# A change to a kernel

A Trainium2 kernel in raw Bass. Each change is traced through the code before it is run; then its result is given, and at the end why.

## The inputs

From the reference program:

~~~python
kernel_name = 'mk_adj_ffn_d1_adj_r2_760814'
_drawn_inputs = setup_inputs
def setup_inputs(seed: int=0):
    np.random.seed(seed)
    _w = jnp.asarray
    def _rec_inputs():
        import jax
        import jax.numpy as jnp
        _gk = jax.random.key(seed)
        x = -0.0002928 + 1 * jax.random.normal(jax.random.fold_in(_gk, 1), (32, 256, 128), jnp.float32)
        _a = jax.random.bernoulli(jax.random.fold_in(_gk, 2), 0.0078125, (256, 256))
        adj = _a.astype(jnp.int32)
        return (x, adj)
    x, adj = _rec_inputs()
    def _L0_gnn_setup():
        import jax, jax.numpy as jnp
        import numpy as np
        NEG_BIG = -9000000000000000.0
        key = jax.random.key(seed)
        k1, k2, k3, k4 = jax.random.split(key, 4)
        bs, N, Fin, Fout = (8, 1024, 128, 128)
        x = jax.random.normal(k1, (bs, N, Fin), dtype=jnp.float32)
        adj = jax.random.randint(k2, (N, N), 0, 2, dtype=jnp.int32)
        W = jax.random.normal(k3, (Fin, Fout), dtype=jnp.float32) * (1.414 / np.sqrt(Fin))
        a = jax.random.normal(k4, (2 * Fout, 1), dtype=jnp.float32) * 0.1
        return {'x': x, 'adj': adj, 'W': W, 'a': a}
    _L0_gnn_all = _L0_gnn_setup()
    _L0_gnn_in = {k: v for k, v in _L0_gnn_all.items() if k in ('W', 'a')}
    del _L0_gnn_all
    def _L0_ffn_setup():
        import jax, jax.numpy as jnp
        import numpy as np
        D_IN, D_HID, D_OUT = (128, 256, 128)
        N_EXPERTS, TOP_K = (64, 2)
        B, S = (8, 2048)
        key = jax.random.key(seed)
        ks = jax.random.split(key, 8)
        scale_in = 1.0 / np.sqrt(D_IN)
        scale_hid = 1.0 / np.sqrt(D_HID)
        return {'x': jax.random.normal(ks[0], (B, S, D_IN), dtype=jnp.float32), 'Wr': jax.random.uniform(ks[1], (D_IN, N_EXPERTS), jnp.float32, -scale_in, scale_in), 'br': jax.random.uniform(ks[2], (N_EXPERTS,), jnp.float32, -scale_in, scale_in), 'W1': jax.random.uniform(ks[3], (N_EXPERTS, D_IN, D_HID), jnp.float32, -scale_in, scale_in), 'b1': jax.random.uniform(ks[4], (N_EXPERTS, D_HID), jnp.float32, -scale_in, scale_in), 'W2': jax.random.uniform(ks[5], (N_EXPERTS, D_HID, D_OUT), jnp.float32, -scale_hid, scale_hid), 'b2': jax.random.uniform(ks[6], (N_EXPERTS, D_OUT), jnp.float32, -scale_hid, scale_hid)}
    _L0_ffn_all = _L0_ffn_setup()
    _L0_ffn_in = {k: v for k, v in _L0_ffn_all.items() if k in ('Wr', 'br', 'W1', 'b1', 'W2', 'b2')}
    del _L0_ffn_all
    return {'x': x, 'adj': adj, 'L0_gnn_W': _L0_gnn_in['W'], 'L0_gnn_a': _L0_gnn_in['a'], 'L0_ffn_Wr': _L0_ffn_in['Wr'], 'L0_ffn_br': _L0_ffn_in['br'], 'L0_ffn_W1': _L0_ffn_in['W1'], 'L0_ffn_b1': _L0_ffn_in['b1'], 'L0_ffn_W2': _L0_ffn_in['W2'], 'L0_ffn_b2': _L0_ffn_in['b2']}
def setup_inputs(seed=0):
    import zlib
    import numpy as np
    out = dict(_drawn_inputs(seed))
    spreads = {}
    factors = {'L0_ffn_b1': 4.989, 'L0_ffn_b2': 2.886}
    for name, (base, spread) in spreads.items():
        noise = np.random.default_rng([zlib.crc32(name.encode()), seed]).standard_normal(out[name].shape)
        drawn = base * np.exp(spread * noise) if base else spread * noise
        out[name] = jnp.asarray(drawn.astype(out[name].dtype))
    for name, factor in factors.items():
        out[name] = (out[name] * factor).astype(out[name].dtype)
    return out
~~~

## The kernel

This version passes the check below. Parts that the changes do not touch are left out, as marked.

~~~python
from contextlib import ExitStack
import concourse.bass as bass
import concourse.mybir as mybir
import numpy as np
F32, BF16, I32, U32 = mybir.dt.float32, mybir.dt.bfloat16, mybir.dt.int32, mybir.dt.uint32
ALU, ACT = mybir.AluOpType, mybir.ActivationFunctionType
P = 128
NG, NN, D = 32, 256, 128
T = NG * NN
NT = T // P
GT = NN // P
NE, HID, TOPK = 64, 256, 2
HC = HID // P
ROW = 132
# ... lines 15 to 17 left out
MID = NG // 2
TILES = TOPK * NT + NE
WB = HID + HC
EPS = 1e-5
ALPHA = 0.2
NEG_BIG = -9000000000000000.0
# ... lines 24 to 30 stand in the diff
UN = 8
TURNS = TILES // UN
NB = 4
CHUNKS = 8
def build(nc, x, adj, W, a, Wr, br, W1, b1, W2, b2, out):
    xs_a = nc.dram_tensor("early_rows", [NE * REG_A, ROW], F32, kind="Internal").ap()
    xs_b = nc.dram_tensor("late_rows", [NE * REG_B, ROW], F32, kind="Internal").ap()
    ys = nc.dram_tensor("expert_results", [TOPK * T, D], F32, kind="Internal").ap()
    x_v = x.rearrange("g (i p) d -> p (g i) d", p=P)
    out_v = out.rearrange("g (i p) d -> p (g i) d", p=P)
    ys_v = ys.rearrange("(k t p) d -> p k t d", k=TOPK, p=P)
# ... lines 42 to 44 left out
    with ctx:
        def sb(name, shape, dt=F32):
            return ctx.enter_context(nc.sbuf_tensor(name, shape, dt))
        def ps(name, shape, dt=F32):
            return ctx.enter_context(nc.psum_tensor(name, shape, dt))
        def sem(name):
            return ctx.enter_context(nc.semaphore(name))
        x_all = sb("x_all", [P, NT, D])
        w1b = sb("w1b", [P, NE, WB])
        w2 = sb("w2", [P, NE, HC, D])
        b2b = sb("b2b", [P, NE * D])
        used = [0]
        def early(*shape, dt=F32, parts=P):
            n = int(np.prod(shape)) * mybir.dt.size(dt) // 4
            v = b2b[0:parts, used[0]:used[0] + n]
            used[0] += n
# ... lines 61 to 65 left out
        xn = [early(GT, D) for _ in range(2)]
        xnT = [early(NN) for _ in range(2)]
        h = [early(GT, D + 1) for _ in range(2)]
        score = [early(GT, NN) for _ in range(2)]
# ... lines 70 to 78 stand in the diff
        a_sb = sb("a_sb", [P, 2])
        wa2 = sb("wa2", [P, 1])
        wa2b = early(P)
# ... lines 82 to 88 left out
        before = sb("before", [P, P], BF16)
        upto = early(P, dt=BF16)
        onesb = early(P, dt=BF16)
        ones1 = early(P, parts=1)
# ... lines 93 to 98 stand in the diff
        rstd = [sb(f"rstd{i}", [P, 2, GT]) for i in range(2)]
        negmax = [sb(f"negmax{i}", [P, GT]) for i in range(2)]
        den = [sb(f"den{i}", [P, GT]) for i in range(2)]
        rden = [sb(f"rden{i}", [P, GT]) for i in range(2)]
        nrden = [sb(f"nrden{i}", [P, GT]) for i in range(2)]
        shift = [sb(f"shift{i}", [P, GT]) for i in range(2)]
        top = [sb(f"top{i}", [P, GT, 8]) for i in range(2)]
        topi = [sb(f"topi{i}", [P, GT, 8], U32) for i in range(2)]
        topf = [sb(f"topf{i}", [P, GT, TOPK]) for i in range(2)]
        first = [early(GT, NE, dt=BF16) for _ in range(2)]
# ... lines 109 to 115 stand in the diff
        left_f = early(NE, parts=1)
        left_i = early(NE, dt=I32, parts=1)
        left_src = early(NE, dt=I32, parts=1)
# ... lines 119 to 121 left out
        n_i = sb("n_i", [NE, 2], I32)
        full_i = sb("full_i", [NE, 1], I32)
        rest_i = sb("rest_i", [NE, 1], I32)
# ... lines 125 to 127 left out
        late_i = sb("late_i", [NE, 1], I32)
# ... lines 129 to 140 left out
        tile_e = sb("tile_e", [1, TILES], I32)
        tile_r = sb("tile_r", [1, TILES], I32)
        xin = [rows[0][:, i // TOPK, i % TOPK, :] for i in range(NB)]
        yout = [rows[1][:, i // TOPK, i % TOPK, 0:D] for i in range(NB)]
        ydest = [dest[i // NB][:, i % NB:i % NB + 1] for i in range(UN)]
        xT = [wide[:, i * P:(i + 1) * P] for i in range(2)]
# ... lines 147 to 154 stand in the diff
        ps_z = bank[2][:, :].rearrange("p (i n) -> p i n", i=GT)
        ps_pT = bank[3][:, :].rearrange("p (i n) -> p i n", i=GT)
        ps_o = bank[4][:, 0:GT * D].rearrange("p (i d) -> p i d", i=GT)
        ps_rank = bank[5][:, 0:GT * NE].rearrange("p (i e) -> p i e", i=GT)
        ps_lg = bank[6][:, 0:GT * NE].rearrange("p (i e) -> p i e", i=GT)
        ps_x2T = bank[7][:, 0:NN]
        f_xT = [bank[0][:, 0:P], bank[1][:, 0:P]]
        f_h = [bank[2 + i][:, 0:HC * P].rearrange("p (c n) -> p c n", c=HC) for i in range(2)]
        f_y = [bank[4 + i][:, 0:D] for i in range(2)]
        x_in = [sem(f"x_in{i}") for i in range(len(X_FIRST))]
        small_in, adj_in, w1_in, w2_in, b2_in = (sem(s) for s in ("small_in", "adj_in", "w1_in", "w2_in", "b2_in"))
        pads_out = sem("pads_out")
        iota_done, consts, pad_done, mask_pre, mask_done = (
# ... lines 168 to 175 stand in the diff
        p_turned, pT_done, o_done, rden_done, shift_done, u_done, um_done, elu_done, x1_done = (
            sem(s) for s in ("p_turned", "pT_done", "o_done", "rden_done", "shift_done", "u_done", "um_done",
                             "elu_done", "x1_done"))
        xn2_done, xn2_turned, xn2T_done, lg_done = (
            sem(s) for s in ("xn2_done", "xn2_turned", "xn2T_done", "lg_done"))
        top_done, topi_done, topf_done, first_done, both_done, kept_done, rank_done, destf_done, dest_done = (
# ... lines 182 to 188 stand in the diff
        gate_sub, gate_exp, gate_add, gate_rec, gates = (
            sem(s) for s in ("gate_sub", "gate_exp", "gate_add", "gate_rec", "gates"))
        xin_in = [sem(f"xin_in{i}") for i in range(NB)]
        y_out = [sem(f"y_out{i}") for i in range(NB)]
        x_turned, xT_done, ydest_done, hid_ps, hid_done, y_ps, y_done = (
            [sem(f"{s}{i}") for i in range(NB)]
            for s in ("x_turned", "xT_done", "ydest_done", "hid_ps", "hid_done", "y_ps", "y_done"))
        wbuf_done = sem("wbuf_done")
        ys_in = [sem(f"ys_in{i}") for i in range(CHUNKS)]
        sum1_done, sum_done, out_done = sem("sum1_done"), sem("sum_done"), sem("out_done")
        def counts_of(engine, u, groups, by=1):
            return {d: held(engine, u * (by * UN // NB) + (1 + d) * by) for d in groups}
        def wait_tile(engine, sems, counts, k):
            count = counts[k // NB]
            if not isinstance(count, int) or count > 0:
                engine.wait_ge(sems[k % NB], count)
        def words_of(engine, words, most):
            _, regs = nc.values_load_multi_w_load_instructions(
                words, engines=(engine,), min_val=0, max_val=most,
                skip_runtime_bounds_check_because="the plan bounds each word that it writes")
            return regs
        def turns(engine, body):
            body(0, True, False)
            with engine.Fori(1, TURNS - 1, 1) as u:
                body(u, False, False)
            body(TURNS - 1, False, True)
        def word_of(engine, word, most):
            return nc.values_load(word, engines=(engine,), min_val=0, max_val=most,
# ... lines 217 to 220 left out
        def held(engine, count):
            return count if isinstance(count, int) else engine.to_reg(count)
        def live(n, lag):
            return not isinstance(n, int) or 0 <= n - lag < NG
        def kinds(n):
            of = [kind for kind, lag in enumerate((0, LAG_RESIDUAL)) if live(n, lag)]
            return slice(of[0], of[-1] + 1) if of else None
        def has(g, back):
            return not isinstance(g, int) or g >= back
        def steps(engine, body):
            def of_int(n):
                return {lag: n - lag + 1 for lag in range(LAG_ROUTE + 1)}
# ... lines 233 to 247 stand in the diff
        block = ctx.enter_context(nc.Block())
        @block.sync
        def _(sp):
            sp.dma_start(x_all[:, 0:4, :], x_v[:, 0:4, :]).then_inc(x_in[0], 16)
            with nc.allow_non_contiguous_dma(reason="256 words of a vector, laid on the partitions"):
                sp.dma_start(a_sb[:, :], a.rearrange("(t f) o -> f (t o)", t=2)).then_inc(small_in, 16)
            sp.dma_start(w_sb[:, 0:D], W).then_inc(small_in, 16)
            sp.dma_start(b1_sb, b1).then_inc(small_in, 16)
            sp.dma_start(x_all[:, 4:12, :], x_v[:, 4:12, :]).then_inc(x_in[1], 16)
            sp.dma_start(x_all[:, 12:NT, :], x_v[:, 12:NT, :]).then_inc(x_in[2], 16)
            sp.wait_ge(pad_done, 2)
            for pads in (pads_a, pads_b):
                sp.dma_start(pads, pad[:, None, :].to_broadcast([P, NE, ROW])).then_inc(pads_out, 16)
            for q in range(W_PARTS):
                e = slice(q * NE // W_PARTS, (q + 1) * NE // W_PARTS)
                sp.wait_ge(o_done, 2 * q + 1)
                sp.dma_start(w1b[:, e, 0:HID], W1[e].rearrange("e d n -> d e n")).then_inc(w1_in, 16)
                sp.wait_ge(o_done, 2 * q + 2)
                for c in range(HC):
                    sp.dma_start(w2[:, e, c, :], W2[e, c * P:(c + 1) * P, :].rearrange("e n d -> n e d"))\
# ... lines 268 to 275 stand in the diff
                  .then_inc(copied, 16)
            sp.wait_ge(o_done, NG)
            sp.wait_ge(lg_done, NG)
# ... lines 279 to 289 stand in the diff
                for k in range(UN):
                    r = row[k]
                    sp.wait_ge(table, 2)
                    wait_tile(sp, ydest_done, counts, k - NB)
                    with sp.If(r < NE * REG_A):
                        sp.dma_start(xin[k % NB], xs_a[bass.ds(within(r, 0, NE * REG_A - P), P), :])\
                          .then_inc(xin_in[k % NB], 16)
                    with sp.Else():
                        sp.dma_start(xin[k % NB], xs_b[bass.ds(within(r - NE * REG_A, 0, NE * REG_B - P), P), :])\
# ... lines 299 to 303 left out
            res = w1b[:, :, :].rearrange("p e w -> p (e w)")[:, 0:TOPK * NT * D]\
                .rearrange("p (k t d) -> p k t d", k=TOPK, t=NT)
            for c in range(CHUNKS):
                t = slice(c * NT // CHUNKS, (c + 1) * NT // CHUNKS)
                for k in range(TOPK):
                    sp.dma_start(res[:, k, t, :], ys_v[:, k, t, :]).then_inc(ys_in[c], 16)
            for c in range(CHUNKS):
                t = slice(c * NT // CHUNKS, (c + 1) * NT // CHUNKS)
                sp.wait_ge(sum_done, (c + 1) * NT // CHUNKS)
                sp.dma_start(out_v[:, t, :], x_all[:, t, :]).then_inc(out_done, 16)
            sp.wait_ge(out_done, 16 * CHUNKS)
        @block.gpsimd
        def _(pool):
# ... lines 317 to 323 left out
            pool.iota(pad[:, D:ROW].bitcast(I32), pattern=[[0, ROW - D]], base=TOPK * T,
                      channel_multiplier=0).then_inc(pad_done, 1)
            pool.memset(half, -0.5).then_inc(iota_done, 1)
# ... lines 327 to 333 stand in the diff
            pool.wait_ge(iota_done, 5)
# ... lines 335 to 353 stand in the diff
                        for k in range(TOPK):
                            pool.indirect_dma_start(
                                out=xs_b if late_half else xs_a, out_offset=bass.IndirectOffsetOnAxis(
                                    ap=dest[q][:, TOPK * i + k:TOPK * i + k + 1], axis=0),
                                in_=rows[q][:, i, k, :], in_offset=None,
                            ).then_inc(scattered[q], 16)
            steps(pool, body)
            def scatter(counts, k):
                pool.wait_ge(setup, 1)
                wait_tile(pool, y_done, counts, k)
                pool.indirect_dma_start(
                    out=ys, out_offset=bass.IndirectOffsetOnAxis(ap=ydest[k], axis=0),
                    in_=yout[k % NB], in_offset=None, bounds_check=TOPK * T - 1, oob_is_err=False,
                ).then_inc(y_out[k % NB], 16)
            with pool.Fori(0, TURNS, 1) as u:
# ... lines 369 to 372 left out
        def _(act):
            for i in range(GT):
                act.dma_start(adj_sb[:, i], adj[i * P:(i + 1) * P, :].rearrange("p (b n) -> p b n", b=2))\
# ... lines 376 to 378 left out
            def body(n, p, late_half, done):
                if live(n, LAG_ROUTE):
                    act.wait_ge(xn2_turned, done[LAG_ROUTE])
                    nc.scalar.copy(xn2T[(p + LAG_ROUTE) % 2], ps_x2T).then_inc(xn2T_done, 1)
                if live(n, LAG_ATTEND):
                    q = (p + LAG_ATTEND) % 2
                    act.wait_ge(score_done, done[LAG_ATTEND])
                    for i in range(GT):
                        ins = nc.scalar.activation(score[q][:, i, :], score[q][:, i, :], ACT.Exp,
                                                   bias=negmax[q][:, i:i + 1], scale=-1.0,
                                                   accum_out=den[q][:, i:i + 1])
                    ins.then_inc(prob_done, 1)
                if live(n, LAG_PROJECT):
                    act.wait_ge(xn_turned, done[LAG_PROJECT])
                    nc.scalar.copy(xnT[(p + LAG_PROJECT) % 2], ps_xT).then_inc(xnT_done, 1)
                if live(n, LAG_ATTEND):
                    act.wait_ge(p_turned, done[LAG_ATTEND])
                    nc.scalar.copy(pT[(p + LAG_ATTEND) % 2], ps_pT).then_inc(pT_done, 1)
                if live(n, LAG_PROJECT):
                    act.wait_ge(h_ps_done, done[LAG_PROJECT])
                    nc.scalar.copy(h[(p + LAG_PROJECT) % 2], ps_h).then_inc(h_done, 1)
                if live(n, LAG_PROJECT):
# ... lines 401 to 403 left out
                    for i in range(GT):
                        ins = nc.scalar.activation(score[q][:, i, :], ps_z[:, i, :], ACT.Relu,
                                                   bias=h[q][:, i, D:D + 1], scale=(1 - ALPHA) / ALPHA)
                    ins.then_inc(relu_done, 1)
                if live(n, LAG_ATTEND):
                    q = (p + LAG_ATTEND) % 2
                    act.wait_ge(o_done, done[LAG_ATTEND])
                    act.wait_ge(rden_done, done[LAG_ATTEND])
                    for i in range(GT):
# ... lines 413 to 430 stand in the diff
            def turn(u, first, last):
                counts = counts_of(act, u, (0, 1))
                for k in range(UN):
                    q = k % 2
                    wait_tile(act, hid_ps, counts, k)
                    for c in range(HC):
                        ins = nc.scalar.activation(hT[q][:, c, :], f_h[q][:, c, :], ACT.Relu,
                                                   bias=wbuf[q][:, HID + c:HID + c + 1])
# ... lines 439 to 441 left out
        def _(dve):
# ... lines 443 to 450 left out
            nc.vector.memset(pad[:, 0:D], 0.0).then_inc(pad_done, 1)
            dve.wait_ge(adj_in, 16 * GT)
            edge = score[0].rearrange("p i (b n) -> p i b n", b=2)
            for i in range(GT):
                ins = nc.vector.tensor_scalar(edge[:, i], adj_sb[:, i], 0.0, -1.0, ALU.is_gt, ALU.add)
            ins.then_inc(mask_pre, 1)
            dve.wait_ge(mask_pre, 1)
            nc.vector.tensor_scalar(mask[:, :, :], score[0], -NEG_BIG, None, ALU.mult).then_inc(mask_done, 1)
            dve.wait_ge(wT_ps, 1)
            nc.vector.tensor_copy(wT, ps_xT[:, 0:D]).then_inc(wT_sb, 1)
            dve.wait_ge(wa_ps, 1)
            nc.vector.tensor_scalar(w_sb[:, D:D + 1], ps_xT[:, D:D + 1], 1 - ALPHA, None, ALU.mult)\
                .then_inc(wa_sb, 1)
# ... lines 464 to 469 stand in the diff
                    wait_apart(dve, relu_done, done[LAG_ATTEND])
                    for i in range(GT):
                        ins = nc.vector.tensor_tensor_reduce(
                            out=score[q][:, i, :], in0=ps_z[:, i, :], in1=score[q][:, i, :],
# ... lines 474 to 484 stand in the diff
                    for i in range(GT):
                        ins = nc.vector.scalar_tensor_tensor(
                            out=elu[q][:, i, :], in0=ps_o[:, i, :], scalar=nrden[q][:, i:i + 1],
                            in1=elu[q][:, i, :], op0=ALU.mult, op1=ALU.min)
                    ins.then_inc(elu_done, 1)
                if live(n, LAG_RESIDUAL):
                    dve.wait_ge(elu_done, done[LAG_RESIDUAL])
                    xg = x_all[:, bass.ds(g * GT, GT), :]
                    nc.vector.tensor_tensor(xg, xg, elu[q], ALU.subtract).then_inc(x1_done, 1)
                if live(n, LAG_ROUTE):
                    q = (p + LAG_ROUTE) % 2
                    wait_apart(dve, lg_done, done[LAG_ROUTE])
                    for i in range(GT):
                        ins_top = nc.vector.max(top[q][:, i, :], ps_lg[:, i, :])
                    ins_top.then_inc(top_done, 1)
# ... lines 500 to 518 stand in the diff
                    dve.wait_ge(topi_done, done[LAG_ROUTE])
                    nc.vector.tensor_copy(topf[q][:, :, :], topi[q][:, :, 0:TOPK]).then_inc(topf_done, 1)
                if live(n, LAG_ATTEND):
                    r = (p + LAG_ATTEND) % 2
                    dve.wait_ge(prob_done, done[LAG_ATTEND])
                    nc.vector.reciprocal(rden[r][:, :], den[r][:, :]).then_inc(rden_done, 1)
                if live(n, LAG_ROUTE):
                    dve.wait_ge(topf_done, done[LAG_ROUTE])
                    for i in range(GT):
                        ins = nc.vector.tensor_scalar(first[q][:, i, :], col[:, 0:NE], topf[q][:, i, 0:1],
                                                      None, ALU.is_equal)
                    ins.then_inc(first_done, 1)
                if live(n, LAG_ATTEND):
                    dve.wait_ge(rden_done, done[LAG_ATTEND])
                    nc.vector.tensor_scalar(nrden[r][:, :], rden[r][:, :], -1.0, None, ALU.mult)
                if live(n, LAG_ROUTE):
                    dve.wait_ge(first_done, done[LAG_ROUTE])
                    for i in range(GT):
                        ins = nc.vector.scalar_tensor_tensor(
                            out=both[q][:, i, :], in0=col[:, 0:NE], scalar=topf[q][:, i, 1:2],
                            in1=first[q][:, i, :], op0=ALU.is_equal, op1=ALU.add)
                    ins.then_inc(both_done, 1)
# ... lines 541 to 546 stand in the diff
                    dve.wait_ge(rank_done, done[LAG_ROUTE])
                    for i in range(GT):
                        for k in range(TOPK):
                            j = TOPK * i + k
                            ins = nc.vector.scalar_tensor_tensor(
                                out=junk[:, j, :], in0=col[:, 0:NE], scalar=topf[q][:, i, k:k + 1],
                                in1=ps_rank[:, i, :], op0=ALU.is_equal, op1=ALU.mult,
                                accum_out=destf[q][:, j:j + 1])
# ... lines 555 to 576 stand in the diff
                nc.vector.tensor_copy(ends[:, 0, :], ps_rank[:, 0, :]).then_inc(ends_done, 1)
                dve.wait_ge(ends_done, 1)
                nc.vector.tensor_tensor(left_f, ends[0:1, 0, :], starts_a[:, 0:NE], ALU.subtract)\
# ... lines 580 to 586 left out
                nc.vector.scalar_tensor_tensor(out=left_src, in0=left_i, scalar=float(-P),
                                               in1=starts_a[:, 0:NE], op0=ALU.add, op1=ALU.add)\
                    .then_inc(left_done, 1)
            dve.wait_ge(b1_ps, 1)
# ... lines 591 to 596 stand in the diff
                made[0] += 1
                ins.then_inc(plan, 1)
# ... lines 599 to 601 left out
            step(nc.vector.tensor_scalar(start_col[:, 0:1], part[0:NE, :], float(REG_A), float(PAD_A),
                                         ALU.mult, ALU.add))
            step(nc.vector.tensor_scalar(start_col[:, 1:2], part[0:NE, :], float(REG_B), float(PAD_B),
                                         ALU.mult, ALU.add))
            dve.wait_ge(endT_done, 1)
            step(nc.vector.tensor_copy(end_col[:, :], bank[0][0:NE, 0:P + 1:P]))
            step(nc.vector.tensor_tensor(n_f[:, :], end_col[:, :], start_col[:, :], ALU.subtract))
# ... lines 609 to 613 left out
            step(nc.vector.scalar_tensor_tensor(out=late_f[:, :], in0=n_f[:, 1:2], scalar=float(P - 1),
                                                in1=rest[:, :], op0=ALU.add, op1=ALU.add))
# ... lines 616 to 618 left out
            step(nc.vector.tensor_tensor(ntb[:, :], full[:, :], late[:, :], ALU.add))
# ... lines 620 to 640 left out
            assert (plan_tiles, made[0]) == (PLAN_TILES, PLAN_ROWS)
            dve.wait_ge(table_ps, 1)
            nc.vector.tensor_copy(tile_e[:, :], bank[1][0:1, 0:TILES]).then_inc(table, 1)
            nc.vector.tensor_scalar(tile_r[:, :], bank[1][0:1, 256:256 + TILES], float(P), None, ALU.mult)\
                .then_inc(table, 1)
            dve.wait_ge(kept_done, NG)
            nc.vector.tensor_tensor(gate_s[:, :], top_all[:, :, 1], top_all[:, :, 0], ALU.subtract)\
# ... lines 648 to 650 left out
            def weights(e, k):
                nc.vector.tensor_copy(wbuf[k % 2], w1b[:, bass.ds(e, 1), :]).then_inc(wbuf_done, 1)
            def turned(counts, k):
                wait_tile(dve, x_turned, counts, k)
                nc.vector.tensor_copy(xT[k % 2], f_xT[k % 2]).then_inc(xT_done[k % NB], 1)
                nc.vector.tensor_copy(ydest[k % UN], xin[k % NB][:, D:D + 1].bitcast(U32))\
# ... lines 657 to 662 left out
            nc.vector.tensor_scalar(gate_s[:, :], gate_e[:, :], 1.0, None, ALU.add).then_inc(gate_add, 1)
            dve.wait_ge(gate_add, 1)
# ... lines 665 to 671 stand in the diff
                e = words_of(mybir.EngineType.DVE, tile_e[0:1, bass.ds(u * UN, UN if last else UN + 2)], NE - 1)
                for k in range(UN):
                    if not last or k + 2 < UN:
                        dve.wait_ge(setup, 1)
# ... lines 676 to 678 left out
                    dve.wait_ge(setup, 1)
                    wait_tile(dve, y_out, dma_counts, k - NB)
                    wait_tile(dve, y_ps, counts, k)
                    nc.vector.tensor_tensor(yout[k % NB], f_y[k % 2],
                                            b2b[:, bass.ds(e[k] * D, D)], ALU.add).then_inc(y_done[k % NB], 1)
# ... lines 684 to 687 left out
            for c in range(CHUNKS):
                dve.wait_ge(ys_in[c], 16 * TOPK)
                for t in range(c * per, (c + 1) * per):
                    nc.vector.scalar_tensor_tensor(
                        out=x_all[:, t, :], in0=res[:, t * D:(t + 1) * D], scalar=top_all[:, t, 0:1],
                        in1=x_all[:, t, :], op0=ALU.mult, op1=ALU.add).then_inc(sum1_done, 1)
                for t in range(c * per, (c + 1) * per):
                    dve.wait_ge(sum1_done, t + 1)
                    nc.vector.scalar_tensor_tensor(
                        out=x_all[:, t, :], in0=res[:, (NT + t) * D:(NT + t + 1) * D],
                        scalar=top_all[:, t, 1:2], in1=x_all[:, t, :],
                        op0=ALU.mult, op1=ALU.add).then_inc(sum_done, 1)
        @block.tensor
        def _(pe):
            mm = nc.tensor.matmul
            pe.wait_ge(consts, 7)
            pe.wait_ge(small_in, 16 * 5)
            nc.tensor.transpose(ps_xT[:, 0:D], w_sb[:, 0:D], ident[:, :]).then_inc(wT_ps, 1)
            pe.wait_ge(wT_sb, 1)
            mm(ps_xT[:, D:D + 2], wT, a_sb[:, :], start=True, stop=True).then_inc(wa_ps, 1)
            pe.wait_ge(iota_done, 6)
            mm(bank[5][:, 0:GT * NE], ones1, starts_a, start=True, stop=True)
# ... lines 710 to 714 left out
            pe.wait_ge(setup, 1)
            pe.wait_ge(mask_done, 1)
            pe.wait_ge(b1_done, 1)
            def count_after(q):
                more = dict(start=False, stop=True, skip_group_check=True)
                mm(ps_rank[:, 0, :], upto, both[q][:, 0, :], **more)
                mm(ps_rank[:, 0, :], onesb, both[q][:, 1, :], **more)
# ... lines 722 to 731 stand in the diff
                    q = (p + LAG_PROJECT) % 2
                    pe.wait_ge(xn_done, done[LAG_PROJECT])
                    for i in range(GT):
                        ins = nc.tensor.transpose(ps_xT[:, i * P:(i + 1) * P], xn[q][:, i, :], ident[:, :])
                    ins.then_inc(xn_turned, 1)
                if live(n, LAG_ROUTE):
                    q = (p + LAG_ROUTE) % 2
                    pe.wait_ge(xn2T_done, done[LAG_ROUTE])
                    for i in range(GT):
                        mm(ps_lg[:, i, :], xn2T[q][:, i * P:(i + 1) * P], wr_sb, start=True, stop=False)
                        ins = mm(ps_lg[:, i, :], ones1, br_sb, start=False, stop=True)
                    ins.then_inc(lg_done, 1)
                if live(n, LAG_ATTEND):
                    q = (p + LAG_ATTEND) % 2
                    pe.wait_ge(prob_done, done[LAG_ATTEND])
# ... lines 747 to 751 left out
                if live(n, LAG_PROJECT):
                    q = (p + LAG_PROJECT) % 2
                    pe.wait_ge(xnT_done, done[LAG_PROJECT])
                    for i in range(GT):
                        ins = mm(ps_h[:, i, :], xnT[q][:, i * P:(i + 1) * P], w_sb, start=True, stop=True)
                    ins.then_inc(h_ps_done, 1)
                if live(n, LAG_PROJECT):
                    q = (p + LAG_PROJECT) % 2
                    if live(n, LAG_ATTEND):
                        pe.wait_ge(score_done, done[LAG_ATTEND])
                    for i in range(GT):
# ... lines 763 to 768 stand in the diff
                    if isinstance(n, int) and n == STEP_MID:
                        count_after(1 - q).then_inc(counted, 1)
                        pe.wait_ge(ends_done, 1)
                        mm(bank[5][:, 0:GT * NE], ones1, starts_b, start=True, stop=True)
                    elif has(g, 1):
                        count_after(1 - q)
                    more = dict(start=False, stop=True, skip_group_check=True)
# ... lines 776 to 791 stand in the diff
            pe.wait_ge(ends_done, 2)
            for i in range(2):
# ... lines 794 to 796 left out
            mm(bank[0][0:NE, 256:257], before[0:NE, 0:NE], ntb[:, :], start=True, stop=False)
            mm(bank[0][0:NE, 256:257], identb[0:NE, 0:NE], ntb[:, :], start=False, stop=True)\
                .then_inc(tin_ps, 1)
            pe.wait_ge(plan, PLAN_ROWS)
            mm(bank[1][0:1, 0:TILES], part[0:NE, :], oh_a, start=True, stop=False)
            mm(bank[1][0:1, 0:TILES], part[0:NE, :], oh_b, start=False, stop=True)
            mm(bank[1][0:1, 256:256 + TILES], onecol[0:NE, :], rv_a, start=True, stop=False)
            mm(bank[1][0:1, 256:256 + TILES], onecol[0:NE, :], rv_b, start=False, stop=True)\
# ... lines 805 to 807 left out
            def to_turn(dma_counts, k):
                wait_tile(pe, xin_in, dma_counts, k)
                nc.tensor.transpose(f_xT[k % 2], xin[k % NB][:, 0:D], ident[:, :]).then_inc(x_turned[k % NB], 1)
            def hidden(counts, k):
                q = k % 2
                wait_tile(pe, xT_done, counts, k)
                for c in range(HC):
                    ins = mm(f_h[q][:, c, :], wbuf[q][:, c * P:(c + 1) * P], xT[q], start=True, stop=True)
# ... lines 816 to 839 left out
def kernel(**inputs):
# ... lines 841 to 844 left out
    for name in INS:
        arrays[name] = np.ascontiguousarray(inputs[name])
        args.append(nc.dram_tensor(name, arrays[name].shape, mybir.dt.from_np(arrays[name].dtype),
                                   kind="ExternalInput").ap())
# ... lines 849 to 851 left out
~~~

## The check

Each version is built for the chip and then run in the instruction-level simulator with its race detector on. The run must end, and the outputs must be finite and agree with the reference within bounds. A version can fail by a data race, a semaphore race, a deadlock, NaN or inf, wrong values, a read of memory that it has not written, or a refusal by the build. The simulator fills memory that was never written with NaN and refuses most reads of bytes that still belong to an earlier tile. The race detector takes semaphore waits and drains, with what follows from them, as order. Queue order serves between TensorE's matmuls and transposes, except in the row-tile case below; on another engine it does not order a compute instruction's write after an earlier compute instruction's read, whatever the distance. It also counts as data races, when nothing orders them, two engines on one PSUM bank and 32-partition quadrant, reads included; two matmuls from different row tiles of one tiling mode into one bank and quadrant; and two Pool instructions in which different Q7 cores both read or both write the same 16 partitions, the cores being counted from each operand's start partition. A wait on an engine's compute instruction covers its earlier compute instructions. Most reads of SBUF or PSUM bytes last written under another tensor's name are refused, padding included.

## Change 1, to the kernel above

~~~diff
--- before.py
+++ after.py
@@ -24,7 +24,8 @@
 LAG_PROJECT, LAG_ATTEND, LAG_RESIDUAL, LAG_ROUTE = 1, 2, 3, 4
 STEPS = NG + LAG_ROUTE
 STEP_MID = MID + LAG_ROUTE
-LOOPS = (range(6, STEP_MID), range(STEP_MID + 2, NG))
+NR = 4
+LOOPS = (range(LAG_ROUTE + NR, STEP_MID), range(STEP_MID + 1, STEP_MID + 9))
 PLAN_TILES, PLAN_ROWS = 14, 27
 W_PARTS = 8
 X_FIRST = (0, 2, 5)
@@ -70,9 +71,7 @@
         pT = [early(GT, NN) for _ in range(2)]
         elu = [early(GT, D) for _ in range(2)]
         xn2T = [early(NN) for _ in range(2)]
-        rows = [sb(f"rows{i}", [P, GT, TOPK, ROW]) for i in range(2)]
         pad = early(ROW)
-        adj_sb = rows[0][:, 0:GT, :, 0:D].bitcast(I32)
         mask = early(GT, NN, dt=BF16)
         w_sb = early(D + 1)
         wT = early(D)
@@ -93,6 +92,11 @@
         starts_a = early(2 * NE, parts=1)
         starts_b = early(2 * NE, parts=1)
         half = early(2, GT)
+        b2_late = NE * D - (NR - 2) * GT * TOPK * ROW
+        rows = [sb(f"rows{i}", [P, GT, TOPK, ROW]) for i in range(2)]
+        rows += [b2b[:, b2_late + i * GT * TOPK * ROW:b2_late + (i + 1) * GT * TOPK * ROW]
+                 .rearrange("p (i k w) -> p i k w", i=GT, k=TOPK) for i in range(NR - 2)]
+        adj_sb = rows[0][:, 0:GT, :, 0:D].bitcast(I32)
         stats = [sb(f"stats{i}", [P, 2, GT, 6]) for i in range(2)]
         mom = [sb(f"mom{i}", [P, 2, GT, 2]) for i in range(2)]
         veps = [sb(f"veps{i}", [P, 2, GT]) for i in range(2)]
@@ -109,7 +113,7 @@
         both = [early(GT, NE, dt=BF16) for _ in range(2)]
         junk = early(GT * TOPK, NE, dt=BF16)
         destf = [sb(f"destf{i}", [P, GT * TOPK]) for i in range(2)]
-        dest = [sb(f"dest{i}", [P, GT * TOPK], U32) for i in range(2)]
+        dest = [sb(f"dest{i}", [P, GT * TOPK], U32) for i in range(NR)]
         top_all = sb("top_all", [P, NT, TOPK])
         gate_e = sb("gate_e", [P, NT])
         gate_s = sb("gate_s", [P, NT])
@@ -147,8 +151,7 @@
         wbuf = [wide[:, 2 * P + i * WB:2 * P + (i + 1) * WB] for i in range(2)]
         hT = [wide[:, 2 * (P + WB) + i * HC * P:2 * (P + WB) + (i + 1) * HC * P]
               .rearrange("p (c n) -> p c n", c=HC) for i in range(2)]
-        assert used[0] <= NE * D
-        print('USED', used[0], NE*D)
+        assert used[0] <= b2_late
         bank = [ps(f"bank{i}", [P, 512]) for i in range(8)]
         ps_xT = bank[0][:, 0:NN]
         ps_h = bank[1][:, 0:GT * (D + 1)].rearrange("p (i d) -> p i d", i=GT)
@@ -168,8 +171,8 @@
             sem(s) for s in ("iota_done", "consts", "pad_done", "mask_pre", "mask_done"))
         wT_ps, wT_sb, wa_ps, wa_sb, setup, b1_ps, b1_done = (
             sem(s) for s in ("wT_ps", "wT_sb", "wa_ps", "wa_sb", "setup", "b1_ps", "b1_done"))
-        stats_done, mom_done, veps_done, rstd_done = (
-            sem(s) for s in ("stats_done", "mom_done", "veps_done", "rstd_done"))
+        xstats_done, x1stats_done, mom_done, veps_done, rstd_done = (
+            sem(s) for s in ("xstats_done", "x1stats_done", "mom_done", "veps_done", "rstd_done"))
         xn_done, xn_turned, xnT_done, h_ps_done, z_done, h_done, relu_done, score_done, prob_done = (
             sem(s) for s in ("xn_done", "xn_turned", "xnT_done", "h_ps_done", "z_done", "h_done",
                              "relu_done", "score_done", "prob_done"))
@@ -182,7 +185,7 @@
             sem(s) for s in ("top_done", "topi_done", "topf_done", "first_done", "both_done", "kept_done",
                              "rank_done", "destf_done", "dest_done"))
         paid = sem("paid")
-        scattered = [sem(f"scattered{i}") for i in range(2)]
+        scattered = [sem(f"scattered{i}") for i in range(NR)]
         counted, ends_done, endT_done, left, left_done, copied, plan, tin_ps, table_ps, table = (
             sem(s) for s in ("counted", "ends_done", "endT_done", "left", "left_done", "copied", "plan",
                              "tin_ps", "table_ps", "table"))
@@ -233,15 +236,15 @@
             at = 0
             for loop in LOOPS:
                 for n in range(at, loop.start):
-                    body(n, n % 2, n >= STEP_MID, of_int(n))
-                with engine.Fori(loop.start, loop.stop - 1, 2) as n:
-                    count = {d: held(engine, n + d) for d in range(1 - LAG_ROUTE, 3)}
-                    for p in range(2):
-                        body(n + p, p, loop.start >= STEP_MID,
-                             {lag: count[p - lag + 1] for lag in range(LAG_ROUTE + 1)})
+                    body(n, n % NR, n >= STEP_MID, of_int(n))
+                with engine.Fori(loop.start, loop.stop - NR + 1, NR) as n:
+                    count = {d: held(engine, n + d) for d in range(1 - LAG_ROUTE, NR + 1)}
+                    for j in range(NR):
+                        body(n + j, (loop.start + j) % NR, loop.start >= STEP_MID,
+                             {lag: count[j - lag + 1] for lag in range(LAG_ROUTE + 1)})
                 at = loop.stop
             for n in range(at, STEPS):
-                body(n, n % 2, n >= STEP_MID, of_int(n))
+                body(n, n % NR, n >= STEP_MID, of_int(n))
         def wait_apart(engine, sem, count):
             engine.wait_ge(setup, 1)
             engine.wait_ge(sem, count)
@@ -268,8 +271,8 @@
                       .then_inc(w2_in, 16)
             sp.wait_ge(left_done, 1)
             sp.wait_ge(pads_out, 32)
-            for i in range(2):
-                sp.wait_ge(scattered[i], GT * TOPK * 16 * MID // 2)
+            for i in range(NR):
+                sp.wait_ge(scattered[i], GT * TOPK * 16 * MID // NR)
             with sp.Fori(0, NE, 1) as e:
                 r = word_of(mybir.EngineType.SP, left_src[0:1, bass.ds(e, 1)], NE * REG_A - P)
                 sp.dma_start(xs_b[bass.ds(e * REG_B + PAD_B - P, P), :], xs_a[bass.ds(r, P), :])\
@@ -279,11 +282,13 @@
             sp.wait_ge(x1_done, NG)
             sp.wait_ge(counted, 2)
             sp.wait_ge(dest_done, NG)
-            sp.dma_start(b2b[:, :], b2.rearrange("e d -> (e d)").partition_broadcast(P)).then_inc(b2_in, 16)
+            b2_flat = b2.rearrange("e d -> (e d)")
+            sp.dma_start(b2b[:, 0:b2_late], b2_flat[0:b2_late].partition_broadcast(P)).then_inc(b2_in, 16)
+            for i in range(NR):
+                sp.wait_ge(scattered[i], GT * TOPK * 16 * NG // NR)
+            sp.dma_start(b2b[:, b2_late:], b2_flat[b2_late:].partition_broadcast(P)).then_inc(b2_in, 16)
             sp.wait_ge(table, 2)
             sp.wait_ge(copied, 16 * NE)
-            for i in range(2):
-                sp.wait_ge(scattered[i], GT * TOPK * 16 * NG // 2)
             def load(u, first, last):
                 row = words_of(mybir.EngineType.SP, tile_r[0:1, bass.ds(u * UN, UN)], NE * (REG_A + REG_B) - P)
                 counts = counts_of(sp, u, (-1, 0))
@@ -327,7 +332,7 @@
             pool.iota(tnum[:, :], pattern=[[1, TILES]], base=0, channel_multiplier=0, **exact)\
                 .then_inc(iota_done, 1)
             pool.wait_ge(mask_pre, 1)
-            for i in range(2):
+            for i in range(NR):
                 for k in range(TOPK):
                     pool.iota(rows[i][:, :, k, D:ROW].bitcast(I32), pattern=[[P, GT], [0, ROW - D]],
                               base=i * NN + k * T, channel_multiplier=1).then_inc(paid, 1)
@@ -335,19 +340,19 @@
             def body(n, p, late_half, done):
                 if n_live := kinds(n):
                     wait_apart(pool, mom_done, done[0])
-                    pool.tensor_scalar(veps[p][:, n_live, :], mom[p][:, n_live, :, 1], EPS, 1.0,
+                    pool.tensor_scalar(veps[p % 2][:, n_live, :], mom[p % 2][:, n_live, :, 1], EPS, 1.0,
                                        ALU.add, ALU.mult).then_inc(veps_done, 1)
                     pool.wait_ge(veps_done, done[0])
-                    pool.tensor_tensor(rstd[p][:, n_live, :], veps[p][:, n_live, :], half[:, n_live, :],
+                    pool.tensor_tensor(rstd[p % 2][:, n_live, :], veps[p % 2][:, n_live, :], half[:, n_live, :],
                                        ALU.pow).then_inc(rstd_done, 1)
                 if live(n, LAG_ROUTE):
-                    g, q = n - LAG_ROUTE, (p + LAG_ROUTE) % 2
-                    if has(g, 2):
-                        ready = held(pool, (g - q) * (GT * TOPK * 16 // 2))
+                    g, q = n - LAG_ROUTE, (p - LAG_ROUTE) % NR
+                    if has(g, NR):
+                        ready = held(pool, (g - q) * (GT * TOPK * 16 // NR))
                         wait_apart(pool, scattered[q], ready)
                         v = rows[q][:, :, :, D:D + 1].bitcast(I32)
-                        pool.tensor_scalar(v, v, float(2 * NN), 0.0, ALU.add, ALU.add).then_inc(paid, 1)
-                    named = held(pool, g + 3) if has(g, 2) else 4
+                        pool.tensor_scalar(v, v, float(NR * NN), 0.0, ALU.add, ALU.add).then_inc(paid, 1)
+                    named = held(pool, g + 1 + NR) if has(g, NR) else TOPK * NR
                     wait_apart(pool, dest_done, done[LAG_ROUTE])
                     pool.wait_ge(paid, named)
                     for i in range(GT):
@@ -413,18 +418,18 @@
                         ins = nc.scalar.activation(elu[q][:, i, :], ps_o[:, i, :], ACT.Exp,
                                                    scale=rden[q][:, i:i + 1])
                     ins.then_inc(u_done, 1)
-                if live(n, 0):
-                    act.wait_ge(shift_done, done[0])
-                    for i in range(GT):
-                        ins = nc.scalar.activation(xn[p][:, i, :], x_all[:, bass.ds(n * GT + i, 1), :],
-                                                   ACT.Identity, bias=shift[p][:, i:i + 1],
-                                                   scale=rstd[p][:, 0, i:i + 1])
-                    ins.then_inc(xn_done, 1)
                 if live(n, LAG_ATTEND):
                     q = (p + LAG_ATTEND) % 2
                     act.wait_ge(u_done, done[LAG_ATTEND])
                     nc.scalar.activation(elu[q], elu[q], ACT.Relu, bias=onecol[:, 0:1], scale=-1.0)\
                         .then_inc(um_done, 1)
+                if live(n, 0):
+                    act.wait_ge(shift_done, done[0])
+                    for i in range(GT):
+                        ins = nc.scalar.activation(xn[p % 2][:, i, :], x_all[:, bass.ds(n * GT + i, 1), :],
+                                                   ACT.Identity, bias=shift[p % 2][:, i:i + 1],
+                                                   scale=rstd[p % 2][:, 0, i:i + 1])
+                    ins.then_inc(xn_done, 1)
             steps(act, body)
             act.wait_ge(gate_sub, 1)
             nc.scalar.activation(gate_e[:, :], gate_s[:, :], ACT.Exp).then_inc(gate_exp, 1)
@@ -464,6 +469,12 @@
             nc.vector.tensor_scalar(wa2[:, :], ps_xT[:, D + 1:D + 2], ALPHA, None, ALU.mult).then_inc(wa_sb, 1)
             dve.wait_ge(wa_sb, 2)
             nc.vector.tensor_scalar(wa2b, onesb, wa2[:, :], None, ALU.mult).then_inc(setup, 1)
+            def x_stats(m, q):
+                if isinstance(m, int) and m in X_FIRST:
+                    dve.wait_ge(x_in[X_FIRST.index(m)], 16)
+                for i in range(GT):
+                    ins = nc.vector.bn_stats(stats[q][:, 0, i, :], x_all[:, bass.ds(m * GT + i, 1), :])
+                ins.then_inc(xstats_done, 1)
             def body(n, p, late_half, done):
                 if live(n, LAG_ATTEND):
                     q = (p + LAG_ATTEND) % 2
@@ -474,11 +485,6 @@
                             scale=-1.0, scalar=3e38, op0=ALU.add, op1=ALU.min,
                             accum_out=negmax[q][:, i:i + 1])
                     ins.then_inc(score_done, 1)
-                if live(n, 0):
-                    if isinstance(n, int) and n in X_FIRST:
-                        dve.wait_ge(x_in[X_FIRST.index(n)], 16)
-                    for i in range(GT):
-                        ins = nc.vector.bn_stats(stats[p][:, 0, i, :], x_all[:, bass.ds(n * GT + i, 1), :])
                 if live(n, LAG_RESIDUAL):
                     g, q = n - LAG_RESIDUAL, (p + LAG_RESIDUAL) % 2
                     dve.wait_ge(um_done, done[LAG_RESIDUAL])
@@ -500,19 +506,22 @@
                 if live(n, LAG_RESIDUAL):
                     wait_apart(dve, x1_done, done[LAG_RESIDUAL])
                     for i in range(GT):
-                        ins = nc.vector.bn_stats(stats[p][:, 1, i, :], x_all[:, bass.ds(g * GT + i, 1), :])
-                if kinds(n):
-                    ins.then_inc(stats_done, 1)
+                        ins = nc.vector.bn_stats(stats[p % 2][:, 1, i, :], x_all[:, bass.ds(g * GT + i, 1), :])
+                    ins.then_inc(x1stats_done, 1)
                 if live(n, LAG_ROUTE):
                     wait_apart(dve, top_done, done[LAG_ROUTE])
                     for i in range(GT):
                         ins = nc.vector.max_index(topi[q][:, i, :], top[q][:, i, :], ps_lg[:, i, :])
                     ins.then_inc(topi_done, 1)
                 if n_live := kinds(n):
-                    wait_apart(dve, stats_done, done[0])
+                    dve.wait_ge(setup, 1)
+                    if live(n, 0):
+                        dve.wait_ge(xstats_done, done[0])
+                    if live(n, LAG_RESIDUAL):
+                        dve.wait_ge(x1stats_done, done[LAG_RESIDUAL])
                     for kind in range(n_live.start, n_live.stop):
                         for i in range(GT):
-                            ins = nc.vector.bn_aggr(mom[p][:, kind, i, :], stats[p][:, kind, i, :])
+                            ins = nc.vector.bn_aggr(mom[p % 2][:, kind, i, :], stats[p % 2][:, kind, i, :])
                     ins.then_inc(mom_done, 1)
                 if live(n, LAG_ROUTE):
                     g = n - LAG_ROUTE
@@ -541,6 +550,8 @@
                 if live(n, LAG_ROUTE):
                     nc.vector.tensor_copy(top_all[:, bass.ds(g * GT, GT), :], top[q][:, :, 0:TOPK])\
                         .then_inc(kept_done, 1)
+                if live(n + 1, 0):
+                    x_stats(n + 1, (p + 1) % 2)
                 if live(n, LAG_ROUTE):
                     if isinstance(n, int) and n == STEP_MID:
                         half_counts()
@@ -555,22 +566,22 @@
                     ins.then_inc(destf_done, 1)
                 if live(n, 0):
                     dve.wait_ge(rstd_done, done[0])
-                    nc.vector.scalar_tensor_tensor(out=shift[p][:, :], in0=mom[p][:, 0, :, 0], scalar=-1.0,
-                                                   in1=rstd[p][:, 0, :], op0=ALU.mult, op1=ALU.mult)\
+                    nc.vector.scalar_tensor_tensor(out=shift[p % 2][:, :], in0=mom[p % 2][:, 0, :, 0], scalar=-1.0,
+                                                   in1=rstd[p % 2][:, 0, :], op0=ALU.mult, op1=ALU.mult)\
                         .then_inc(shift_done, 1)
                 if live(n, LAG_ROUTE):
                     dve.wait_ge(destf_done, done[LAG_ROUTE])
-                    nc.vector.tensor_copy(dest[q][:, :], destf[q][:, :]).then_inc(dest_done, 1)
+                    nc.vector.tensor_copy(dest[(p - LAG_ROUTE) % NR][:, :], destf[q][:, :]).then_inc(dest_done, 1)
                 if live(n, LAG_RESIDUAL):
-                    g, q = n - LAG_RESIDUAL, (p + LAG_RESIDUAL) % 2
+                    g, q = n - LAG_RESIDUAL, (p - LAG_RESIDUAL) % NR
                     dve.wait_ge(rstd_done, done[0])
-                    if has(g, 2):
-                        dve.wait_ge(scattered[q], (g - q) * (GT * TOPK * 16 // 2))
+                    if has(g, NR):
+                        dve.wait_ge(scattered[q], (g - q) * (GT * TOPK * 16 // NR))
                     for i in range(GT):
                         ins = nc.vector.tensor_scalar(
                             rows[q][:, i, :, 0:D],
                             x_all[:, bass.ds(g * GT + i, 1), :].to_broadcast([P, TOPK, D]),
-                            mom[p][:, 1, i, 0:1], rstd[p][:, 1, i:i + 1], ALU.subtract, ALU.mult)
+                            mom[p % 2][:, 1, i, 0:1], rstd[p % 2][:, 1, i:i + 1], ALU.subtract, ALU.mult)
                     ins.then_inc(xn2_done, 1)
             def half_counts():
                 dve.wait_ge(counted, 1)
@@ -591,6 +602,7 @@
             nc.vector.tensor_copy(w1b[:, :, HID:WB].rearrange("p e c -> p c e"),
                                   bank[0][:, 0:HC * NE].rearrange("p (c e) -> p c e", c=HC)).then_inc(b1_done, 1)
             dve.wait_ge(mask_done, 1)
+            x_stats(0, 0)
             steps(dve, body)
             made = [0]
             def step(ins):
@@ -665,7 +677,7 @@
             nc.vector.reciprocal(top_all[:, :, 0], gate_s[:, :]).then_inc(gate_rec, 1)
             dve.wait_ge(gate_rec, 1)
             nc.vector.tensor_tensor(top_all[:, :, 1], top_all[:, :, 0], gate_e[:, :], ALU.mult).then_inc(gates, 1)
-            dve.wait_ge(b2_in, 16)
+            dve.wait_ge(b2_in, 32)
             def turn(u, first, last):
                 counts = counts_of(dve, u, (0, 1) if last else (0, 1, 2))
                 dma_counts = counts_of(dve, u, (-1, 0), 16)
@@ -722,10 +734,9 @@
                 return mm(ps_rank[:, 1, :], upto, both[q][:, 1, :], **more)
             def body(n, p, late_half, done):
                 if live(n, LAG_ROUTE):
-                    q = (p + LAG_ROUTE) % 2
                     pe.wait_ge(xn2_done, done[LAG_ROUTE])
                     for i in range(GT):
-                        ins = nc.tensor.transpose(ps_x2T[:, i * P:(i + 1) * P], rows[q][:, i, 0, 0:D],
+                        ins = nc.tensor.transpose(ps_x2T[:, i * P:(i + 1) * P], rows[(p - LAG_ROUTE) % NR][:, i, 0, 0:D],
                                                   ident[:, :])
                     ins.then_inc(xn2_turned, 1)
                 if live(n, LAG_PROJECT):
@@ -763,6 +774,16 @@
                         mm(ps_z[:, i, :], wa2b, xnT[q], start=True, stop=False)
                         ins = mm(ps_z[:, i, :], identb[:, :], mask[:, i, :], start=False, stop=True)
                     ins.then_inc(z_done, 1)
+                if live(n, LAG_ATTEND):
+                    q = (p + LAG_ATTEND) % 2
+                    pe.wait_ge(pT_done, done[LAG_ATTEND])
+                    if live(n, LAG_RESIDUAL):
+                        pe.wait_ge(elu_done, done[LAG_RESIDUAL])
+                    for i in range(GT):
+                        for j in range(GT):
+                            ins = mm(ps_o[:, i, :], pT[q][:, j, i * P:(i + 1) * P], h[q][:, j, 0:D],
+                                     start=(j == 0), stop=(j == GT - 1))
+                    ins.then_inc(o_done, 1)
                 if live(n, LAG_ROUTE):
                     g, q = n - LAG_ROUTE, (p + LAG_ROUTE) % 2
                     pe.wait_ge(both_done, done[LAG_ROUTE])
@@ -776,16 +797,6 @@
                     mm(ps_rank[:, 0, :], before[:, :], both[q][:, 0, :], **more)
                     mm(ps_rank[:, 1, :], onesb, both[q][:, 0, :], **more)
                     mm(ps_rank[:, 1, :], before[:, :], both[q][:, 1, :], **more).then_inc(rank_done, 1)
-                if live(n, LAG_ATTEND):
-                    q = (p + LAG_ATTEND) % 2
-                    pe.wait_ge(pT_done, done[LAG_ATTEND])
-                    if isinstance(n, int) and not live(n, LAG_ROUTE) and live(n, LAG_RESIDUAL):
-                        pe.wait_ge(elu_done, done[LAG_RESIDUAL])
-                    for i in range(GT):
-                        for j in range(GT):
-                            ins = mm(ps_o[:, i, :], pT[q][:, j, i * P:(i + 1) * P], h[q][:, j, 0:D],
-                                     start=(j == 0), stop=(j == GT - 1))
-                    ins.then_inc(o_done, 1)
             steps(pe, body)
             pe.wait_ge(dest_done, NG)
             count_after((NG - 1) % 2).then_inc(counted, 1)
~~~

### Trace

1. The hunks in order.
 - Constants: `NR = 4`; `LOOPS` becomes range(8, 20) and range(21, 29).
 - `rows`: slots 0 and 1 stay tensors; slots 2 and 3 become views of the tail of `b2b`. `dest` gets four slots. The assert becomes `used[0] <= b2_late`.
 - `stats_done` splits into `xstats_done` and `x1stats_done`; `scattered` gets four semaphores.
 - `steps` unrolls by four, with p = n % 4.
 - SP: scattered counts divided by NR; the b2 load is split in two.
 - Pool: four slots of iotas, new `ready`, `named` and step 4*NN.
 - ACT: the `elu` Relu moves before the `xn` activations.
 - DVE: `x_stats` runs a step ahead; `dest` and `rows` are indexed modulo 4; the `b2_in` wait becomes 32.
 - PE: the transposes read the new `rows` slot; the `ps_o` matmuls move before the rank matmuls and wait on `elu_done`.

2. Loop coverage. First Fori(8, 17, 4): n = 8, 12, 16, so bodies 8 to 19. Step 20 is unrolled with `late_half` true. Second Fori(21, 26, 4): n = 21, 25, so bodies 21 to 28; then 29 to 35 unrolled. p is (8+j)%4 = j and (21+j)%4, both n % 4. Counts needed are j-lag+1, from -3 to 4; `range(1 - LAG_ROUTE, NR + 1)` gives -3 to 4. Every step occurs once, and parity p % 2 is preserved for the (p+lag)%2 slots.

3. Do the slot numbers and scattered counts fit? Each group adds 2*2*16 = 64 to its slot. For g = 4, q = 0: `ready` = 4*16 = 64, one earlier use. At n = 21, g = 17, q = (1-4)%4 = 1: 16*16 = 256, the four uses by g = 1, 5, 9, 13. The last, g = 31, q = 3: 28*16 = 448, seven uses. In `body` on DVE the residual slot at n = 21 is (1-3)%4 = 2 for g = 18, which agrees. First register steps have g = 4 (route) and 5 (residual), so `has` being true for registers is right. SP's mid total is 256 and final 512. Each slot's later scatters come after Pool's own wait for the earlier ones, so no later increment can stand in. The counts hold.

4. `paid`: 4*2 = 8 iotas, and groups 0 to 3 wait 8. Group 4 adds one and waits 4+1+4 = 9; group 31 waits 36 = 8+28. The index advance `NR * NN` = 1024 matches four groups. The Pool rewrite follows waits for 8 and for the slot's scatter, hence is ordered.

5. Who writes rows 2 and 3 before their scatter? Pool iotas fill columns D to ROW and DVE fills 0:D, all under `b2b`. The scatter waits `paid` and `dest_done` of its group, and the latter follows DVE's row writes one step earlier. No unwritten word remains.

6. Does reuse of `rows` and `dest` race? DVE writes `rows[g%4]` after waiting the scatter of g-4; `dest[g%4]` is written a step later, so that wait covers it too. PE's transpose of group g-4 ran at step g; `lg_done` from it was waited by DVE there, well before step g+3. Slot reuse is ordered.

7. Space in `b2b`: b2_late = 8192 - 2*528 = 7136 words. The printed `early` calls total about 6477 words; lines 82 to 88 and 129 to 140 are left out, so the assert cannot be fully checked. The two moved slots add no tensor, and `dest` grows 32 bytes per partition.

8. b2 load. The first DMA covers 0:7136, where the `early` buffers sit, under the same printed waits as before. The second covers the tail, after all four `scattered` reach 512. PE's tail reads are covered by `lg_done` = NG, DVE's writes by `dest_done` = NG, and Pool's by the scatters they precede. Two DMAs share `b2_in`, but DVE waits for the full 32; the Trainium skill warns that intermediate values prove nothing.

9. Tile loads into `rows[0]` still follow the scattered waits, which merely moved earlier on SP. `ydest` overwrites `dest[0]` and `dest[1]` through the xin, transpose, DVE chain, hence later too. That one is closed.

10. `xstats_done`: `x_stats(0, 0)` gives 1, and step n waits n+1 before issuing `x_stats(n + 1)`. `x1stats_done` waits n-2 = g+1. At n = 31, `live(32, 0)` is false; the second loop reaches m = 29 only. Input waits at m = 0, 2, 5 all fall outside the loops, before any read of their tiles (groups 2 to 5 and 6 on).

11. Does `x_stats(n + 1)` overwrite `stats` that `bn_aggr` of step n-1 still reads? Queue order on DVE would not settle it. `mom_done` of n-1 leads Pool to `rstd_done`, and DVE waits that in step n-1 at the shift. Closed. `x1` overwriting `x_all` for a group follows the `xstats_done` wait of three steps earlier.

12. `mom` reuse at step n: the row write of step n-2 reaches DVE again through `xn2_done` and `lg_done` in step n-1; the shift of n-2 returns through `xn_done`, the projection and `relu_done`, waited at the head of step n. Both are ordered.

13. PE's earlier `ps_o`. Its last readers are ACT's exponent and DVE's elu of group n-3, and `elu_done` with count n-2 covers both through `um_done`. ACT then writes `elu` of group n-2, whose slot DVE read for group n-4 in step n-1; `elu_done` of step n covers that earlier DVE read. `h` and `pT` reuse still passes through ACT's `o_done` wait.

14. Can the new order block? PE waits `elu_done`, DVE's elu needs `um_done` from ACT step n-1, and DVE has no wait on `o_done` or the rank before it. ACT's `xn` now follows `um`, and `um` needs only `u_done`. At n = 35 no `ps_o` work exists and the rank stands alone. No cycle forms.

15. Operands: `rows` views are four-dimensional at partition 0, legal for Pool, DVE, PE and DMA. Semaphores grow by three, to roughly 130 by the printed names. More held registers per loop (8 counts instead of 6, plus per-slot counts) are a build risk that the page cannot settle.

16. Weighing: no race, count error or cycle was found. The riskiest new access is the b2 tail load over rows 2 and 3, closed by `sp.wait_ge(scattered[i], GT * TOPK * 16 * NG // NR)` together with `lg_done`. The remaining doubts are the `early` total and register pressure, both build matters. The forecast is a pass.

Verdict before the run: it passes the check (chance of passing: 85 in 100).

### Result

The version failed with a data race.

~~~text
RaceCondition: Single-core race (core 0)
READ(nrden0) without proper synchronization with prior op WRITE(nrden0) which is DVE instruction #36, but this READ is only synchronized with DVE instructions through #35.
Prior Instruction I-2070 : DVE TensorScalarPtr wait:S[rden_done]>=1 out=[dt.float32@nrden0_set:[[2, 128], [1, 2]]] in=[dt.float32@rden0_set:[[2, 128], [1, 2]], -1] op0=AluOpType.mult reverse0=False op1=AluOpType.bypass reverse1=False apply_transpose=False is_tensor_scalar_addr=False is_scalar_tensor_tensor=False is_tensor_tensor_scan=False negate_second_output=False 
Current Instruction I-2080 : DVE TensorScalarPtr wait:S[um_done]>=1 out=[dt.float32@b2b_set+3588:[[8192, 128], [1, 128]]] in=[dt.float32@bank4_set:[[512, 128], [1, 128]], dt.float32@nrden0_set:[[2, 128], [1, 1]], dt.float32@b2b_set+3588:[[8192, 128], [1, 128]]] op0=AluOpType.mult reverse0=False op1=AluOpType.min reverse1=False apply_transpose=False is_tensor_scalar_addr=False is_scalar_tensor_tensor=True is_tensor_tensor_scan=False negate_second_output=False 
~~~

## Trying a fix

The READ is I-2080, the residual `scalar_tensor_tensor` of group 0 at step 3, after `um_done` >= 1. The WRITE is I-2070, DVE #36, the `nrden` multiply of step 2; it increments nothing. Coverage stops at #35, the reciprocal behind `rden_done`, for which ACT's `elu` exponent waits. Before the change ACT waited `shift_done` for `xn` between that exponent and the `elu` Relu, and the shift follows #36 on DVE, so `um_done` carried the write. Moving the Relu ahead of `xn` removed this. Group 1, at steps 3 and 4, is exposed too; from step 4 on, the `rank_done` wait after `both_done` covers the write. A repair must order the multiply before the next step's read. Its own semaphore does so for all 32 groups and keeps the new ACT order; `shift_done` stops at 32 and would need other counts late.

~~~diff
--- before.py
+++ after.py
@@ -172,6 +172,6 @@
         wT_ps, wT_sb, wa_ps, wa_sb, setup, b1_ps, b1_done = (
             sem(s) for s in ("wT_ps", "wT_sb", "wa_ps", "wa_sb", "setup", "b1_ps", "b1_done"))
-        xstats_done, x1stats_done, mom_done, veps_done, rstd_done = (
-            sem(s) for s in ("xstats_done", "x1stats_done", "mom_done", "veps_done", "rstd_done"))
+        xstats_done, x1stats_done, mom_done, veps_done, rstd_done, nrden_done = (
+            sem(s) for s in ("xstats_done", "x1stats_done", "mom_done", "veps_done", "rstd_done", "nrden_done"))
         xn_done, xn_turned, xnT_done, h_ps_done, z_done, h_done, relu_done, score_done, prob_done = (
             sem(s) for s in ("xn_done", "xn_turned", "xnT_done", "h_ps_done", "z_done", "h_done",
@@ -489,4 +489,5 @@
                     g, q = n - LAG_RESIDUAL, (p + LAG_RESIDUAL) % 2
                     dve.wait_ge(um_done, done[LAG_RESIDUAL])
+                    dve.wait_ge(nrden_done, done[LAG_RESIDUAL])
                     for i in range(GT):
                         ins = nc.vector.scalar_tensor_tensor(
@@ -540,5 +541,6 @@
                 if live(n, LAG_ATTEND):
                     dve.wait_ge(rden_done, done[LAG_ATTEND])
-                    nc.vector.tensor_scalar(nrden[r][:, :], rden[r][:, :], -1.0, None, ALU.mult)
+                    nc.vector.tensor_scalar(nrden[r][:, :], rden[r][:, :], -1.0, None, ALU.mult)\
+                        .then_inc(nrden_done, 1)
                 if live(n, LAG_ROUTE):
                     dve.wait_ge(first_done, done[LAG_ROUTE])
~~~

The multiply for group g raises `nrden_done` to g + 1 at step g + 2. The read at step g + 3 waits for `done[LAG_RESIDUAL]`, also g + 1, so the order holds and nothing blocks, up to 32. The register count already exists. The cost is one semaphore. The other reuse formerly helped by `shift_done` was recounted and closes through `relu_done`, `lg_done` or `elu_done`; a hidden later race or an unprinted line is the remaining risk. Chance of passing: 82 in 100.

The patched version passed the check.

The run confirms that `nrden_done` closes the reported race and that nothing hidden behind it fails; it was not run on a chip. The patch cures the fault that the check reports: the counts end at 32 for 32 groups and ACT's new order stays. The extra wait is needed only for groups 0 and 1; later groups have it through `rank_done` anyway. That group 1 was bare is read from the code, not shown by the run.

## Why change 1 failed

The check takes semaphore waits and drains as order, and no queue order between two DVE instructions, so a write without an increment is covered only by a drain or by a wait that descends from a later instruction. Before the change, `act.wait_ge(shift_done, done[0])` stood ahead of the Relu that raises `um_done` and supplied that.

On a chip, the Trainium skill's VectorE page measures stale same-engine reads but finds that one intervening DVE op removes them. Here `x_stats`, the shift and two score reductions intervene, so only the checker objects, as far as that measurement reaches.

The trace in hindsight. Step 14 went wrong. It noticed that "ACT's `xn` now follows `um`, and `um` needs only `u_done`", but asked only whether this could block. It never asked what the old position of the `shift_done` wait had ordered for readers of `um_done`. Step 13 used `um_done` for `ps_o` and `elu`, and left the third operand of the same instruction, `nrden`, unvisited.

The printed code shows it: at steps 2 and 3 `live(n, LAG_ROUTE)` is false, so neither `both_done` nor `rank_done` covers the write. From the write to the elu of step 3 DVE waits on `rstd_done`, `setup`, `relu_done` and `um_done`, and in the failing version none of them descends from the write or from a later DVE instruction. The patched version adds the one wait that does.

Recounted and right: 8 counts against 6, three more semaphores, 7136 words for `b2_late`, 6477 printed words. Step 16's "no race, count error or cycle was found" rests on the missed operand, and the forecast of a pass fell with it.

To carry over. When a block holding a wait moves behind an instruction whose semaphore another engine waits on, list every operand that the waiter reads or writes and find which relied on the moved wait. Do it separately for the first steps, where other stages are not yet live, and begin with instructions that carry no increment.
